# A change to a kernel

A Trainium2 kernel in raw Bass. Each change is traced through the code before it is run; then its result is given, and at the end why.

## The inputs

The reference program's inputs, by name, type and shape:

~~~text
x: float32 [64, 128, 256]
ctx_1024: float32 [64, 128, 256]
L0_xattn_igate_w: float32 [4, 768]
L0_xattn_igate_b: float32 [4]
L0_xattn_fgate_w: float32 [4, 768]
L0_xattn_fgate_b: float32 [4]
L0_xattn_out_w: float32 [256]
L0_ffn_weight: float32 [256, 256]
L1_xattn_Wq: float32 [256, 256]
L1_xattn_Wkv: float32 [256, 512]
L1_ffn_w_gate: float32 [1024, 256]
L1_ffn_w_up: float32 [1024, 256]
L1_ffn_w_down: float32 [256, 1024]
~~~

## The kernel

This version passes the check below. Parts that the changes do not touch are left out, as marked.

~~~python
from contextlib import ExitStack
import concourse.bass as bass
from concourse import mybir
P = 128
B = 64
E = 256
NH = 4
DH = E // NH
EC = E // P
GB = 4
NG = B // GB
INNER = 1024
IC = INNER // P
HEAD_ROOT = 8.0
AUG = DH + 1
VG = E + 2 * NH + NH
BANKS = 8
# ... lines 18 to 21 left out
OFFSET = 1536.0
DEPTH = 4
HALF = IC // 2
HALVED = B - 2
CODE = 8388608.0 + 0x6600
# ... lines 27 to 30 left out
F16 = mybir.dt.float16
BF16 = mybir.dt.bfloat16
U16 = mybir.dt.uint16
STAGES = ("TB", "TC", "DX", "MB", "T1", "QK", "F0", "UA", "TX", "UB", "VG", "T2", "SC", "TA", "GA", "WT", "O")
NEW = {"TX", "VG", "GA", "TA"}
MID = {"TB", "DX", "MB", "QK", "UA", "UB"}
OLD = {"T1", "F0", "T2", "SC", "WT", "O"}
USES = {"KQ": 2, "GT": 1, "TB": 1, "TC": 2, "TX": 2, "UA": 2, "UB": 2, "TA": 1, "GA": 1, "GQ": 1, "MB": 1, "WS": 1, "W0": 1}
def uses(stages):
    return [(s, i) for s in stages for i in range(USES.get(s, GB))]
def stages(*groups):
    return [s for s in STAGES if any(s in g for g in groups)]
FIRST = uses(("TC", "TX", "KQ", "GQ", "VG", "GT", "GA", "TA"))
SECOND = uses(("TB", "TC", "DX", "MB", "QK", "WS", "UA", "TX", "UB", "W0", "VG", "TA", "GA"))
BODY = uses(stages(NEW, MID, OLD))
def body(z):
    return uses(stages(NEW, MID, OLD))
def half(b):
    return ("UA" if b < GB // 2 else "UB"), b % (GB // 2)
class Banks:
    def __init__(self, order, start):
        count = [sum(1 for i in range(start) if i % BANKS == k) for k in range(BANKS)]
        self.at = {}
        self.stages = list(dict.fromkeys(stage for stage, _ in order))
        for i, use in enumerate(order):
# ... lines 56 to 60 left out
class Places:
    def __init__(self, places, count):
        self.at = {}
        self.stages = tuple(places)
# ... lines 65 to 70 left out
    def part(self, *stages):
        some = Places({}, None)
        some.at, some.stages = self.at, stages
# ... lines 74 to 83 left out
def build(nc, x, ctx_in, ig_w, ig_b, fg_w, fg_b, out_w, w0, wq, wkv, w_gate, w_up, w_down, out):
    rows_q = nc.dram_tensor("rows_q", [B, P, E], BF16, kind="Internal").ap()
    with ExitStack() as ctx:
        def sb(name, shape, dt=F32):
            return ctx.enter_context(nc.sbuf_tensor(name, shape, dt))
        def sem(name):
            return ctx.enter_context(nc.semaphore(name))
        banks = ctx.enter_context(nc.psum_tensor("bank", [P, BANKS, 512], F32))
        ps = [banks[:, k, :] for k in range(BANKS)]
        ident = sb("ident", [P, P])
        ident_h = sb("ident_h", [P, P], F16)
        upto = sb("upto", [P, P])
        before = sb("before", [P, P])
# ... lines 97 to 104 left out
        running = sb("running", [P, P])
        below = sb("below", [P, 2])
        magic = sb("magic", [P, 1])
        zero = sb("zero", [P, 4])
        WX = sb("WX", [P, EC, VG])
        WGQ = sb("WGQ", [P, EC, 32])
# ... lines 111 to 113 left out
        GT = sb("GT", [P, EC, E])
        W0T = sb("W0T", [P, EC, E])
        WGU = sb("WGU", [P, EC, 2, INNER], BF16)
        WD = sb("WD", [P, IC, E], F16)
# ... lines 118 to 138 left out
        spl = [sb(f"spl{p}", [P, P], BF16) for p in range(2)]
# ... lines 140 to 147 left out
        am = sb("am", [P, P])
        am_run = sb("am_run", [P, P])
        ncs = sb("ncs", [P, P])
        r1 = sb("r1", [P, P])
        hi_b = sb("hi_b", [P, P], BF16)
        mid_b = sb("mid_b", [P, P], BF16)
        mT = sb("mT", [P, P])
        D = sb("D", [P, GB, NH, P])
        C = sb("C", [P, GB, NH, P])
# ... lines 157 to 236 left out
        am_ready = sem("am_ready")
        sstep = sem("sstep")
        spl_ready = sem("spl_ready")
        m_ready = sem("m_ready")
# ... lines 241 to 245 left out
        FB = 4
        fx = [xg[:, 0, :, :], xg[:, 1, :, :], cg[:, 0, :, :], cg[:, 1, :, :]]
        fn = raw[:, 0:GB, :]
        fr = raw[:, GB:2 * GB, :]
        famax = sb("famax", [P, FB])
        fscale = sb("fscale", [P, FB])
        fs127 = sb("fs127", [P, FB])
        back = sb("back", [P, B, 2])
# ... lines 254 to 256 left out
        fh = [flat(vg[k])[:, 0:INNER + 1] for k in (1, 2)]
        fhr = flat(wtmp).rearrange("p (i n) -> p i n", i=2)
        fhr_low = fhr.bitcast(F16).rearrange("p i (n w) -> p i n w", w=2)[:, :, :, 0]
        fhT = sb("fhT", [P, 2, INNER], F16)
        us_flat = flat(us).bitcast(F16)[:, 0:2 * INNER].rearrange("p (i n) -> p i n", i=2)
        turned = [[s[:, k // 2, k % 2 * HALF * P:(k % 2 + 1) * HALF * P] for k in range(3)] for s in (fhT, us_flat)]
        fw = flat(usq).bitcast(F16)[:, 0:2 * HALF * P].rearrange("p (i n) -> p i n", i=2)
        w_tern = [rows(fqT, E, F16)[:, 0:2, :]]
        halves_turned = flat(fhT).bitcast(U16).rearrange("p (w k t) -> p w k t", w=2, t=P)
        w_half = sb("w_half", [P, 2 * INNER], F16)
        w_words = {n: flat(w_half).bitcast(F16 if n == 3 else BF16) for n in (1, 2, 3)}
        hmax = sb("hmax", [P, FB])
        hinv = sb("hinv", [P, FB])
        hscale = sb("hscale", [P, FB])
        hback = sb("hback", [P, 2 * FB])
        fy = nrm[:, 0:2, :]
        fo = [x1, x2]
        f_in = [sem(f"f_in{p}") for p in range(4)]
        f_out = [sem(f"f_out{p}") for p in range(2)]
# ... lines 276 to 279 left out
        f_q = sem("f_q")
        x_turned = [sem(f"x_turned{s}") for s in range(2)]
        q_out = sem("q_out")
        f_hm = sem("f_hm")
        f_guard = sem("f_guard")
        f_w = sem("f_w")
        h_turned = [sem(f"h_turned{s}") for s in range(3)]
        f_hinv = sem("f_hinv")
        f_hs = sem("f_hs")
# ... lines 289 to 294 stand in the diff
        g_full, g_clear = sem("g_full"), sem("g_clear")
        u_full, u_clear = sem("u_full"), sem("u_clear")
        h_full, h_clear = sem("h_full"), sem("h_clear")
        o_full, o_clear = sem("o_full"), sem("o_clear")
        held = {"dve": sem("held_dve"), "pool": sem("held_pool"), "sp": sem("held_sp")}
        def hold(name, eng, semaphore, value):
            eng.wait_ge(semaphore, value)
            eng.sem_inc(held[name], 1)
        bG, bU, bank_o = 2, 4, [ps[0], ps[1]]
        gate, up = (banks[:, k:k + 2, :].rearrange("p k n -> p (k n)") for k in (bG, bU))
        bank_h = [ps[k].bitcast(F16) for k in (6, 7)]
        x2_last, x3_last = hh, qn
        block = ctx.enter_context(nc.Block())
        def grp(t, g):
            return t[bass.ds(g * GB, GB), :, :].rearrange("b s e -> s b e")
        def schedule(eng, turn):
            turn(Banks(FIRST, 0), 0, None, None, None, None, 0, 0)
            turn(Banks(SECOND, len(FIRST)), 1, 0, None, None, None, 1, 1)
            at = len(FIRST) + len(SECOND)
            for z in range(NG - 2):
                y, w = (z - k if z >= k else None for k in (1, 2))
                turn(Banks(body(z), at), z + 2, z + 1, z, y, w, z % 2, (z + 2) % 3)
                at += len(body(z))
        fore, aft = last_places()
        @block.sync
        def _(sp):
# ... lines 321 to 353 left out
            def weight_turned(n):
                sp.wait_ge(w_whole, n)
                for k in range(2):
                    words = w_words[n][:, k * INNER:(k + 1) * INNER]
# ... lines 358 to 389 left out
            for g in range(4):
                sp.dma_start(fx[g], grp(out, g)).then_inc(f_in[g], 16)
            store(NG - 2)
            def group_out(g):
                sp.wait_ge(f_done, FB * g + FB)
                sp.dma_start(grp(out, g), fo[g % 2][:, :, :]).then_inc(f_out[g % 2], 16)
                if g + 4 < NG:
                    sp.dma_start(fx[g % 4], grp(out, g + 4)).then_inc(f_in[g % 4], 16)
            def product_turned(i):
                hold("sp", sp, f_w, i + 1)
                if i > 2:
                    hold("sp", sp, o_full, i - 2)
                sp.dma_start_transpose(turned[1][i % 3].rearrange("p (c t) -> p c t", c=HALF),
                                       fw[:, i % 2, :]).then_inc(h_turned[i % 3], 16)
            def ffn_block(i):
                if i % 2 == 1 and i + 3 < B:
                    hold("sp", sp, u_full, i + 1)
                    rows_turned(i // 2 + 2)
                if 1 < i < HALVED + 2:
                    product_turned(i - 2)
                if i % FB == 3 and i > 2 * FB:
                    group_out(i // FB - 2)
            for i in range(B):
# ... lines 413 to 416 left out
                if i == 7:
                    sp.wait_ge(x3_ready, GB * NG)
                    sp.dma_start(grp(out, NG - 1), x3_last[:, :, :]).then_inc(x_out, 16)
                if i == FB * (NG - 6):
                    sp.wait_ge(x_out, 16 * NG)
                for g in range(NG - 3, NG):
                    if i == FB * (g - 1):
                        sp.wait_ge(q_out, 16 * (g + 1) + 16)
# ... lines 425 to 431 stand in the diff
            sp.wait_ge(f_last, 16 * FB)
        @block.tensor
        def _(pe):
            pe.wait_ge(consts, 1)
            def keep_awake(o, count):
                for _ in range(count):
                    pe.transpose(o[:, 0:P], ident[:, :], ident[:, :])
            pe.wait_ge(wprep, 1)
            for c in range(EC):
                pe.transpose(ps[6][:, 8 * c:8 * c + 8], grow[:, c * P:(c + 1) * P], ident[0:8, 0:8])
                mm = pe.transpose(ps[6][:, 16 + 8 * c:24 + 8 * c], gsum[:, c * P:(c + 1) * P], ident[0:8, 0:8])
            mm.then_inc(wpe, 1)
            pe.matmul(ps[7][:, 0:1], brow_at[:, :, :].rearrange("o b g -> o (b g)"), ones[0:1, 0:1], start=True, stop=True)
            pe.matmul(ps[7][:, 128:128 + E], ones[0:1, :], orow[:, :], start=True, stop=True).then_inc(wpe, 1)
            def turn(bank, n, m, z, y, w, p, r):
                q = 1 - p
                def open_(stage, i=0):
                    k, value = bank(stage, i)
                    pe.wait_ge(clear[k], value)
                    return ps[k]
                def shut(mm, stage, i=0):
                    mm.then_inc(full[bank(stage, i)[0]], 1)
                def moved(stage, i=0):
                    k, value = bank(stage, i)
                    pe.wait_ge(clear[k], value + 1)
                def gate_rows(o):
                    for i in range(GB // 2):
                        moved("TX", i)
                    for c in range(EC):
                        for b in range(GB):
                            mm = pe.matmul(o[32 * b:32 * b + 32, 3 * P:4 * P], WGQ[:, c, :], qcT[p][:, c, b, :],
                                           start=(c == 0), stop=(c == EC - 1), skip_group_check=True)
                    return mm
                for stage in bank.stages:
                    if stage == "QK":
                        for pair in range(GB // 2):
                            o = [open_("QK", 2 * pair + odd) for odd in range(2)]
                            for i in range(GB):
                                b, c = 2 * pair + i // 2, i % 2
                                mm = [pe.matmul(o[odd][:, i * P:(i + 1) * P],
# ... lines 472 to 474 left out
                            for odd in range(2):
                                shut(mm[odd], "QK", 2 * pair + odd)
                    if stage == "WS":
                        o = open_("WS")
                        pe.wait_ge(wprep, 5)
                        shut(pe.matmul(o[:, 0:4], ones[:, :], part_abs[:, :], start=True, stop=True), "WS")
                    if stage == "W0":
                        pe.wait_ge(tern, 1)
                        o = open_("W0").bitcast(F16)
                        for d in range(4):
                            mm = pe.transpose(o[:, d * P:(d + 1) * P],
                                              w_tern[0][:, d % 2, (d // 2) * P:(d // 2 + 1) * P], ident_h[:, :])
                        shut(mm, "W0")
                    if stage == "DX":
                        pe.wait_ge(spl_ready, m + 1)
# ... lines 490 to 493 left out
                        for b in range(GB):
                            pe.matmul(o[b][:, :], spl[q][tile[b], :], pick[tile[b], :, :],
                                      start=True, stop=False, skip_group_check=True)
                        for h in range(NH):
                            mm = [pe.matmul(o[b][:, h * P:(h + 1) * P], unpick[tile[b], h, :], spl[q][tile[b], :],
                                            start=False, stop=True, skip_group_check=True) for b in range(GB)]
                        for b in range(GB):
                            shut(mm[b], "DX", b)
                    if stage == "TC":
                        pe.wait_ge(c_in[p], 8 * (n - p) + 16)
                        for i in range(GB // 2):
                            o = open_("TC", i)
                            for c in range(EC):
                                for k in range(2):
                                    mm = pe.transpose(o[:, (2 * c + k) * P:(2 * c + k + 1) * P],
                                                      cg[:, p, 2 * i + k, c * P:(c + 1) * P], ident[:, :])
                            shut(mm, "TC", i)
                    if stage == "TX":
                        for i in range(GB // 2):
                            o = open_("TX", i)
                            pe.wait_ge(qn_ready, GB * n + 2 * i + 2)
                            for c in range(EC):
                                for k in range(2):
                                    mm = pe.transpose(o[:, (2 * c + k) * P:(2 * c + k + 1) * P],
                                                      qn[:, 2 * i + k, c * P:(c + 1) * P], ident[:, :])
                            shut(mm, "TX", i)
                    if stage in ("TA", "TB"):
                        rows_at, turned = (0, qcT[p]) if stage == "TA" else (1, qcT[q])
                        o = open_(stage)
                        if isinstance(n, int) and n == 0:
                            moved("GT")
                        for c in range(EC):
                            mm = pe.matmul(o[:, :], GT[:, c, rows_at * P:(rows_at + 1) * P],
                                           turned[:, EC + c, :, :].rearrange("p b t -> p (b t)"),
                                           start=(c == 0), stop=(c == EC - 1))
                        shut(mm, stage)
                    if stage == "KQ":
                        pe.wait_ge(wload[1], 32)
                        for i in range(2):
                            o = open_("KQ", i)
                            for r in range(EC):
                                for c in range(EC):
                                    mm = pe.transpose(o[:, c * E + r * P:c * E + (r + 1) * P],
                                                      w_qk[:, 2 * i + r, c * P:(c + 1) * P], ident[:, :])
                            shut(mm, "KQ", i)
                    if stage == "GT":
                        o = open_("GT")
                        moved("KQ", 0)
                        moved("KQ", 1)
                        for f in range(EC):
                            for c in range(EC):
                                mm = pe.matmul(o[:, f * E:(f + 1) * E], w_qkT[:, 2 + c, f * P:(f + 1) * P],
                                               w_qkT[:, c, :], start=(c == 0), stop=(c == EC - 1))
                        shut(mm, "GT")
# ... lines 548 to 550 left out
                    if stage == "VG":
                        if isinstance(n, int) and n == 0:
                            pe.wait_ge(wload[6], 16)
                        for b in range(GB):
                            o = open_("VG", b)
                            if "TC" in bank.stages:
                                moved("TC", b // 2)
                            elif b == 0:
                                pe.wait_ge(ctx_joined, 2 * n - 2)
                            for c in range(EC):
                                mm = pe.matmul(o[:, 0:VG], qcT[p][:, EC + c, b, :], WX[:, c, :],
                                               start=(c == 0), stop=(c == EC - 1))
                            if b == GB - 1:
                                moved(*(("GQ", 0) if "GQ" in bank.stages else half(b)))
                                mm = pe.transpose(o[:, 3 * P:4 * P], gate_turned[:, :], ident[:, :])
                            shut(mm, "VG", b)
                    if stage == "GA":
                        o = open_("GA")
# ... lines 569 to 573 left out
                        shut(pe.matmul(o[:, P:2 * P], lf, upto[:, :], start=True, stop=True), "GA")
                    if stage == "MB":
                        o = open_("MB")
                        pe.wait_ge(m_ready, m + 1)
                        picked = ident[:, :].rearrange("p (b j) -> p b j", j=32)[:, :, NH:2 * NH]
                        shut(pe.matmul(o[:, 0:16], mT[:, :], picked, start=True, stop=True), "MB")
                    if stage in ("UA", "UB"):
                        for b in range(GB):
# ... lines 582 to 586 left out
                            if b % 2 == 0:
                                moved("QK", b)
                                moved("QK", b + 1)
                            for h in range(NH):
                                mm = pe.matmul(o[:, h * AUG:(h + 1) * AUG], C[:, b, h, :],
                                               vaug[q][:, b, h, :], start=True, stop=True)
                            if b == GB - 1 and n is not None:
                                mm = gate_rows(o)
                            shut(mm, *half(b))
                    if stage in ("T1", "T2"):
                        src = x1 if stage == "T1" else x2_last if z == NG - 1 else x2
                        for b in range(GB):
# ... lines 599 to 603 left out
                            else:
                                moved("F0", b)
                            for c in range(EC):
                                mm = pe.transpose(o[:, c * P:(c + 1) * P], src[:, b, c * P:(c + 1) * P], ident[:, :])
                            shut(mm, stage, b)
                    if stage == "F0":
                        for b in range(GB):
                            o = open_("F0", b)
                            moved("T1", b)
                            for c in range(EC):
                                mm = pe.matmul(o[:, 0:E], x1T[:, b, c * P:(c + 1) * P], W0T[:, c, :],
                                               start=(c == 0), stop=(c == EC - 1))
                            shut(mm, "F0", b)
                    if stage == "SC":
                        for b in range(GB):
                            o = open_("SC", b)
                            moved("T2", b)
                            for c in range(EC):
                                mm = pe.matmul(o[:, 0:P], x2T[:, b, c * P:(c + 1) * P],
                                               keyT[p][:, c, b * P:(b + 1) * P],
                                               start=(c == 0), stop=(c == EC - 1))
                            shut(mm, "SC", b)
                    if stage == "WT":
                        for b in range(GB):
                            o = open_("WT", b)
                            moved("SC", b)
                            shut(pe.transpose(o[:, 0:P], ew[:, b, :], ident[:, :]), "WT", b)
                    if stage == "O":
                        for b in range(GB):
                            o = open_("O", b)
                            moved("WT", b)
# ... lines 635 to 637 left out
            def gate_up(i, s, g):
                pe.wait_ge(x_turned[i // 2 % 2], 16 * (i // 4) + 16)
                for which, (k, clear_k, full_k) in enumerate(((bG, g_clear, g_full), (bU, u_clear, u_full))):
                    pe.wait_ge(clear_k, i + 1)
                    for half in range(2):
                        for c in range(EC):
                            mm = pe.matmul(ps[k + half], fqT[:, i // 2 % 2, c, i % 2 * P:(i % 2 + 1) * P],
                                           WGU[:, c, which, half * 512:(half + 1) * 512],
                                           start=(c == 0), stop=(c == EC - 1))
                    mm.then_inc(full_k, 1)
            def product_rows(i):
# ... lines 649 to 654 stand in the diff
                pe.wait_ge(o_clear, i + 1)
# ... lines 656 to 661 stand in the diff
                                   start=(c == 0), stop=(c == IC - 1))
                mm.then_inc(o_full, 1)
            def last_rows_out(b):
                k, value = aft("O", b)
                pe.wait_ge(clear[k], value + 1)
            turn(fore.part("TB", "DX", "MB", "QK", "T1", "UA", "UB", "F0", "T2", "SC"),
                 None, NG - 1, NG - 2, None, None, 0, NG % 3)
            turn(aft.part("T1", "F0"), None, None, NG - 1, None, None, 1, (NG + 1) % 3)
# ... lines 670 to 677 left out
            for i in range(B):
                if i > 0:
                    gate_up(i, i % FB, i // FB)
# ... lines 681 to 686 left out
                if i >= DEPTH:
                    down(i - DEPTH)
            product_rows(B - 2)
            down(B - 4)
            product_rows(B - 1)
            down(B - 3)
            down(B - 2)
            down(B - 1)
        @block.scalar
        def _(act):
            act.preload_act_table_set("natural_log_exp_and_others")
            act.wait_ge(wpe, 1)
            for c in range(EC):
                act.activation(WGQ[:, c, 0:2 * NH], ps[6][:, 8 * c:8 * c + 8], ACT.Copy, scale=8.0)
                a = act.activation(WX[:, c, E:E + 8], ps[6][:, 16 + 8 * c:24 + 8 * c], ACT.Copy)
            a.then_inc(wcopy, 1)
            act.wait_ge(wpe, 2)
            act.activation(gate_bias[:, :], ps[7][:, 0:1], ACT.Copy)
            act.activation(head_scale[:, :], ps[7][:, 128:128 + E], ACT.Copy, scale=HEAD_ROOT, bias=HEAD_ROOT).then_inc(wcopy, 1)
# ... lines 706 to 721 left out
            def whole_rows(g):
                act.wait_ge(f_r, GB * g + GB)
                act.wait_ge(q_out, 16 * g + 16)
                act.activation(fq[:, :, :], fr, ACT.Copy, bias=-CODE).then_inc(f_q, 1)
# ... lines 726 to 728 left out
            def whole_half(g, k):
                if k == 0:
                    act.wait_ge(f_r, GB * g + GB)
                    act.wait_ge(q_out, 16 * g + 16)
                    act.activation(fq[:, 0:2, :], fr[:, 0:2, :], ACT.Copy, bias=-CODE).then_inc(f_half, 1)
                else:
                    act.wait_ge(f_half, g - NG + 4)
                    act.activation(fq[:, 2:4, :], fr[:, 2:4, :], ACT.Copy, bias=-CODE).then_inc(f_q, 1)
# ... lines 737 to 744 left out
            def filled(bank, stage, i=0):
                k, value = bank(stage, i)
                act.wait_ge(full[k], value)
                return ps[k], clear[k]
# ... lines 749 to 793 left out
            def turn(bank, n, m, z, y, w, p, r):
# ... lines 795 to 805 left out
                def w0_copy():
                    o, done = filled(bank, "W0")
                    act.activation(flat(W0T), o.bitcast(F16)[:, 0:2 * E], ACT.Identity,
                                   scale=mean_abs[:, 0:1]).then_inc(done, 1)
                def weight_words(n):
# ... lines 811 to 818 left out
                    act.activation(dst, src, ACT.Copy, bias=-CODE).then_inc(w_whole, 1)
# ... lines 820 to 836 left out
                if "TC" in bank.stages:
# ... lines 838 to 872 left out
                if "W0" in bank.stages:
# ... lines 874 to 903 left out
                if n is not None:
                    o, done = filled(bank, "GA")
                    act.activation(ncs[:, :], o[:, P:2 * P], ACT.Copy)
                    act.activation(am[:, :], o[:, 0:P], ACT.Copy).then_inc(done, 1)
# ... lines 908 to 932 left out
            def silu(i, s, g):
# ... lines 934 to 936 left out
                act.activation(fsil[:, s % 2, :], gate, ACT.Silu, scale=back[:, i, 0:1]).then_inc(g_clear, 1)
            def last_heads(b):
                o, done = filled(aft, "O", b)
                act.activation(x3_last[:, b, :], o[:, 0:E], ACT.Identity, scale=einv[:, b:b + 1]).then_inc(done, 1)
            def whole_products(i):
                act.wait_ge(f_hr, i + 1)
                if i > 1:
                    act.wait_ge(h_turned[(i - 2) % 3], 16 * ((i - 2) // 3) + 16)
                act.activation(fw[:, i % 2, :], fhr[:, i % 2, HALF * P:], ACT.Copy, bias=-CODE).then_inc(f_w, 1)
            def product_t(i):
# ... lines 947 to 953 stand in the diff
                act.wait_ge(f_hback, i + 1)
                act.wait_ge(o_full, i + 1)
                if i > 1:
                    act.wait_ge(f_done, i - 1)
                act.activation(fy[:, i % 2, :], bank_o[i % 2][:, 0:E], ACT.Identity,
                               scale=hback[:, i % (2 * FB):i % (2 * FB) + 1]).then_inc(o_clear, 1)
            for i in range(B):
                silu(i, i % FB, i // FB)
                if i == 0:
                    act.wait_ge(inved, NG)
                    for b in range(GB):
                        last_heads(b)
                if 1 < i < HALVED + 2:
                    whole_products(i - 2)
                if i > 1:
                    product_t(i - 2)
# ... lines 970 to 982 stand in the diff
            pool.memset(ident_h[:, :], 0.0)
            pool.memset(upto[:, :], 1.0)
            pool.memset(before[:, :], 1.0)
            pool.memset(minus_half[:, :], -0.5)
            pool.memset(magic[:, :], CODE)
            pool.memset(brow_at[:, :, :], 0.0)
            pool.memset(WGQ[:, :, :], 0.0)
            pool.memset(zero[:, :], 0.0)
# ... lines 991 to 1005 left out
            for m in (ident, ident_h):
# ... lines 1007 to 1012 left out
            def power(i, group):
                if i == 3:
                    pool.wait_ge(aggr[3], GB * group + GB)
                    pool.tensor_scalar(ve[3][:, :], mv[3][:, :, 1], LN_EPS, 1.0, ALU.add, ALU.mult).then_inc(veps[3], 1)
                pool.wait_ge(veps[i], group + 1)
                pool.tensor_tensor(rs[i][:, :], ve[i][:, :], minus_half[:, 0:GB], ALU.pow).then_inc(rstd[i], 1)
            def shifts(i, group):
                pool.wait_ge(rstd[i], group + 1)
                pool.tensor_tensor(shift[i][:, :], mv[i][:, :, 0], rs[i][:, :], ALU.mult).then_inc(mean_rstd[i], 1)
                pool.wait_ge(mean_rstd[i], group + 1)
                pool.tensor_tensor(shift[i][:, :], zero[:, 0:GB], shift[i][:, :],
                                   ALU.subtract).then_inc(shift_ready[i], 1)
# ... lines 1025 to 1030 left out
            def scale_heads(bank, b):
                k, value = bank(*half(b))
                pool.wait_ge(clear[k], value + 1)
                pool.tensor_tensor(hh[:, b, :].rearrange("p (h d) -> p h d", h=NH), us[:, b, :, 0:DH],
                                   head_scale[:, :].rearrange("p (h d) -> p h d", h=NH),
                                   ALU.mult).then_inc(h_scaled, 1)
# ... lines 1037 to 1044 left out
            def turn(bank, n, m, z, y, w, p, r):
                if "WS" in bank.stages:
# ... lines 1047 to 1053 left out
                if n is not None and "WS" not in bank.stages:
# ... lines 1055 to 1070 left out
                if n is not None:
                    for b in range(GB):
# ... lines 1073 to 1075 left out
                        pool.tensor_tensor(vaug[p][:, b, :, 0:DH], cg[:, p, b, :].rearrange("p (h d) -> p h d", h=NH),
                                           mean, ALU.subtract).then_inc(vaug_ready, 1)
# ... lines 1078 to 1102 left out
            def last_x3(b):
                k, value = aft("O", b)
                pool.wait_ge(clear[k], value + 1)
                pool.tensor_tensor(x3_last[:, b, :], x3_last[:, b, :], x2_last[:, b, :], ALU.add).then_inc(x3_ready, 1)
            def normalise_row(g, src, b):
                pool.wait_ge(shift_ready[3], g + 1)
                pool.wait_ge(f_r, GB * g)
                pool.tensor_scalar(fn[:, b, :], src[:, b, :], rs[3][:, b:b + 1], shift[3][:, b:b + 1],
                                   ALU.mult, ALU.add).then_inc(f_n, 1)
# ... lines 1112 to 1118 stand in the diff
                                   ALU.mult, ALU.mult).then_inc(f_hback, 1)
            def ffn_round(i):
# ... lines 1121 to 1128 stand in the diff
                if s == 0:
                    pool.wait_ge(f_out[g % 2], 8 * (g - g % 2) + 16)
                    pool.wait_ge(f_in[g % 4], 4 * (g - g % 4) + 16)
                pool.wait_ge(o_clear, i + 3)
                pool.tensor_tensor(fo[g % 2][:, s, :], fy[:, i % 2, :], fx[g % 4][:, s, :], ALU.add).then_inc(f_done, 1)
            for i in range(B):
                if i == 0:
                    last_x3(0)
                    last_x3(1)
                product_scales(i)
                ffn_round(i)
                if i == 0:
                    last_x3(2)
                    last_x3(3)
# ... lines 1143 to 1150 stand in the diff
                dve.sem_inc(clear[k], 1)
            for freed, spare in ((g_clear, 1), (u_clear, 1), (h_clear, 2), (o_clear, 2)):
                dve.sem_inc(freed, spare)
            dve.sem_inc(q_out, 16)
            for p in range(2):
                dve.sem_inc(f_out[p], 16)
            chain = [0]
            def link(ins):
# ... lines 1159 to 1161 left out
            def statistics(i, src, group):
# ... lines 1163 to 1167 left out
                if i < 3:
                    dve.wait_ge(aggr[i], GB * group + GB)
                    dve.tensor_scalar(ve[i][:, :], mv[i][:, :, 1], LN_EPS, 64.0 if i == 0 else 1.0,
                                      ALU.add, ALU.mult).then_inc(veps[i], 1)
# ... lines 1172 to 1177 left out
            def part_sum(n):
                dve.wait_ge(wload[2 + n], 16)
                dve.tensor_reduce(part_abs[:, n:n + 1], w_raw[n], AX.XY, ALU.add,
                                  apply_absolute_value=True).then_inc(wprep, 1)
            def means(bank):
                k, value = bank("WS")
                dve.wait_ge(full[k], value)
                dve.tensor_scalar(mean_abs[:, 0:1], ps[k][:, 0:1], 1.0 / (E * E), Q_EPS, ALU.mult, ALU.max)
                link(dve.tensor_scalar(mean_abs[:, 1:4], ps[k][:, 1:4], 1.0 / (INNER * E), Q_EPS, ALU.mult, ALU.max))
                link(dve.reciprocal(mean_inv[:, :], mean_abs[:, :]))
                dve.sem_inc(means_ready, 1)
                dve.sem_inc(clear[k], 1)
            def ternary_w0():
                link(dve.tensor_scalar(w_raw[0], w_raw[0], mean_inv[:, 0:1], ROUND, ALU.mult, ALU.add))
                link(dve.tensor_scalar(w_raw[0], w_raw[0], ROUND, 1.0, ALU.subtract, ALU.min))
                link(dve.tensor_scalar(w_raw[0], w_raw[0], -1.0, None, ALU.max))
                link(dve.tensor_reduce(w0_mean[:, :], w_raw[0], AX.X, ALU.add, negate=True))
                link(dve.tensor_scalar(w0_mean[:, :], w0_mean[:, :], 1.0 / E, None, ALU.mult))
                for c in range(EC):
                    turned_in = dve.tensor_scalar(w_tern[0][:, c, :], w_raw[0][:, c, :], w0_mean[:, c:c + 1], None,
                                                  ALU.add)
                turned_in.then_inc(tern, 1)
            def clip(n):
                dve.wait_ge(w_round, n)
                dve.tensor_scalar(w_raw[n], w_raw[n], CODE + 1.0, CODE - 1.0, ALU.min, ALU.max).then_inc(tern, 1)
# ... lines 1203 to 1207 left out
            def row_scales(y):
                dve.wait_ge(f_am, GB * y + GB)
                dve.tensor_scalar(fscale[:, :], famax[:, :], Q_EPS, 1.0 / 127.0, ALU.max, ALU.mult).then_inc(f_sc, 1)
                dve.wait_ge(f_sc, 2 * y + 1)
                dve.reciprocal(fs127[:, :], fscale[:, :]).then_inc(f_sc, 1)
            def row_back(y):
                dve.tensor_tensor(back[:, bass.ds(y * GB, GB), :], fscale[:, :].unsqueeze(2).broadcast_to([P, GB, 2]),
                                  mean_abs[:, 1:3].unsqueeze(1).broadcast_to([P, GB, 2]), ALU.mult).then_inc(fsc1, 1)
# ... lines 1216 to 1224 left out
            dve.tensor_tensor(gsum[:, :], grow[:, E:2 * E], grow[:, 2 * E:3 * E], ALU.add).then_inc(wprep, 1)
            dve.wait_ge(consts, 1)
            link(dve.tensor_reduce(row_is[:, :], ident[:, :].rearrange("p (b j) -> p j b", j=32), AX.X, ALU.add))
            link(dve.tensor_reduce(row_of[:, :, :].rearrange("p t h -> p (t h)"),
                                   row_is[:, 0:24].rearrange("p (k r) -> p r k", r=2 * NH), AX.X, ALU.add))
            dve.tensor_reduce(below[:, 0:1], row_is[:, 8:24], AX.X, ALU.add, negate=True)
            dve.tensor_reduce(below[:, 1:2], row_is[:, 16:24], AX.X, ALU.add, negate=True)
            link(dve.tensor_reduce(kind[:, :], row_of[:, :, :], AX.X, ALU.add))
            link(dve.tensor_tensor(keep[:, :], kind[:, 1:2], kind[:, 0:1], ALU.subtract))
            dve.tensor_scalar(running[:, :], ones[:, :], keep[:, 0:1], 3.0e38, ALU.mult, ALU.mult)
            dve.tensor_copy(pick[:, :, :], row_of[:, 0, :].unsqueeze(2).broadcast_to([P, NH, P]))
            link(dve.tensor_scalar(unpick[:, :, :], row_of[:, 1, :].unsqueeze(2).broadcast_to([P, NH, P]), -1.0, None,
                                   ALU.mult))
            dve.sem_inc(ready, 1)
            for n in range(3):
                part_sum(n)
            def filled(bank, stage, i=0):
                k, value = bank(stage, i)
                dve.wait_ge(full[k], value)
                return ps[k], clear[k]
            def moved(bank, stage, i):
                k, value = bank(stage, i)
                dve.wait_ge(clear[k], value + 1)
            def cut_product(bank, m, pair):
                dve.wait_ge(d_cut, GB * m + 2 * pair + 2)
                for odd in range(2):
                    o, done = filled(bank, "QK", 2 * pair + odd)
                    view = [t[:, 2 * pair:2 * pair + 2, odd::2, :] for t in (C, D)]
                    dve.tensor_tensor(view[0], o[:, :].rearrange("p (b h s) -> p b h s", b=2, h=2),
                                      view[1], ALU.mult).then_inc(done, 1)
            def x2_rows(bank, z, dst):
                dve.wait_ge(rstd[1], z + 1)
                for b in range(GB):
                    o, done = filled(bank, "F0", b)
                    dve.scalar_tensor_tensor(out=dst[:, b, :], in0=o[:, 0:E], scalar=rs[1][:, b:b + 1],
                                             in1=x1[:, b, :], op0=ALU.mult, op1=ALU.add).then_inc(done, 1)
            def head_sums(bank, m, q):
                for b in range(GB):
                    moved(bank, *half(b))
                    dve.tensor_reduce(hvar[:, 4 * b:4 * b + 4], usq[:, b, :, :], AX.X, ALU.add).then_inc(u_copied, 1)
                sums = us[:, :, :, DH:AUG].rearrange("p b h o -> p (b h o)")
                dve.scalar_tensor_tensor(out=hn[:, :], in0=sums, scalar=-1.0, in1=sums,
                                         op0=ALU.mult, op1=ALU.max).then_inc(hchain, 1)
# ... lines 1268 to 1270 left out
                dve.tensor_scalar(hn[:, :], he[:, :], NORM_EPS, 1e18, ALU.add, ALU.min).then_inc(hchain, 1)
                dve.wait_ge(hchain, 4 * m + 3)
                dve.scalar_tensor_tensor(out=he[:, :], in0=hn[:, :], scalar=LN_EPS * DH, in1=hn[:, :],
                                         op0=ALU.mult, op1=ALU.mult).then_inc(hchain, 1)
                dve.wait_ge(hchain, 4 * m + 4)
                dve.wait_ge(u_copied, GB * m + GB)
                dve.tensor_tensor(hv[:, :], hvar[:, :], he[:, :], ALU.add).then_inc(h_var, 1)
            def row_maxima(bank, z):
                for b in range(GB):
                    k, value = bank("SC", b)
                    dve.wait_ge(full[k], value)
                    dve.tensor_reduce(rawmax[:, b:b + 1], ps[k][:, 0:P], AX.X, ALU.max,
# ... lines 1283 to 1285 left out
                dve.tensor_tensor(negmax[:, :], rawmax[:, :], rs[2][:, :], ALU.mult).then_inc(maxed, 1)
            def heads_out(m, q):
# ... lines 1288 to 1290 left out
                dve.tensor_tensor(heads, heads, hr[:, :].unsqueeze(2).broadcast_to([P, GB * NH, DH]),
                                  ALU.mult).then_inc(h_out, 1)
                dve.wait_ge(h_out, m + 1)
                dve.tensor_tensor(x1[:, :, :], xg[:, q, :, :], hh[:, :, :], ALU.add).then_inc(x1_ready, 1)
            def inverse(bank, z):
                moved(bank, "SC", GB - 1)
                dve.reciprocal(einv[:, :], esum[:, :]).then_inc(inved, 1)
                dve.wait_ge(inved, z + 1)
            def x3_rows(bank, z, src, dst, batches=range(GB)):
                if 0 < z < NG - 1:
                    dve.wait_ge(x_out, 16 * z)
                for b in batches:
                    o, done = filled(bank, "O", b)
                    dve.scalar_tensor_tensor(out=dst[:, b, :], in0=o[:, 0:E], scalar=einv[:, b:b + 1],
                                             in1=src[:, b, :], op0=ALU.mult, op1=ALU.add).then_inc(done, 1)
                    if b == GB - 1:
                        moved(bank, "O", b)
                        dve.sem_inc(x3_ready, GB)
# ... lines 1309 to 1314 stand in the diff
                if "WS" in bank.stages:
                    part_sum(3)
                if m is not None:
                    cut_product(bank, m, 0)
                    cut_product(bank, m, 1)
                if "WS" in bank.stages:
                    means(bank)
                    ternary_w0()
                if y is not None:
                    statistics(3, x3, y)
                if z is not None:
                    x2_rows(bank, z, x2)
                    moved(bank, "F0", GB - 1)
# ... lines 1328 to 1330 left out
                if "WS" in bank.stages:
# ... lines 1332 to 1338 left out
                if n is not None:
                    moved(bank, "VG", GB - 1)
                    dve.tensor_tensor(gates[:, :, :], vg[r][:, :, E:E + 2 * NH], gate_q[:, :, :], ALU.add).then_inc(gstep, 1)
# ... lines 1342 to 1344 left out
                if n is not None:
                    dve.wait_ge(g_log, n + 1)
                    dve.tensor_tensor(nlf[:, :, 0:24].rearrange("p b (k h) -> p b k h", h=NH),
                                      gneg[:, :, :].unsqueeze(2).broadcast_to(rep),
                                      glog[:, :, :].unsqueeze(2).broadcast_to(rep), ALU.add).then_inc(g_ready, 1)
                if isinstance(n, int) and n == 0:
                    o, _ = filled(bank, "GT")
                    dve.tensor_reduce(gt_mean[:, :], o[:, :].rearrange("p (f e) -> p f e", f=EC), AX.X,
                                      ALU.add).then_inc(gt_centred, 1)
                    dve.wait_ge(gt_centred, 1)
                    dve.tensor_scalar(gt_mean[:, :], gt_mean[:, :], -1.0 / (16.0 * E), None,
# ... lines 1356 to 1378 stand in the diff
                if m is not None:
                    dve.wait_ge(x1_ready, m + 1)
                    statistics(1, x1, m)
            schedule(dve, turn)
            cut_product(fore, NG - 1, 0)
            cut_product(fore, NG - 1, 1)
            statistics(3, x3, NG - 3)
            head_sums(fore, NG - 1, 1)
            x2_rows(fore, NG - 2, x2)
            moved(fore, "F0", GB - 1)
# ... lines 1389 to 1394 left out
            moved(aft, "F0", GB - 1)
# ... lines 1396 to 1414 left out
            def ffn_mul(i):
                g, s = i // FB, i % FB
# ... lines 1417 to 1419 left out
                dve.wait_ge(g_clear, i + 2)
                if i > 1:
                    dve.wait_ge(f_hr, i - 1)
                dve.scalar_tensor_tensor(out=fh[i % 2][:, 0:INNER], in0=up, scalar=back[:, i, 1:2],
                                         in1=fsil[:, i % 2, :], op0=ALU.mult, op1=ALU.mult).then_inc(u_clear, 1)
                dve.wait_ge(u_clear, i + 2)
                if i < 2:
                    dve.wait_ge(f_guard, 2)
                else:
                    dve.wait_ge(f_hback, max(i - 3, 1))
                dve.tensor_reduce(hmax[:, s:s + 1], fh[i % 2], AX.X, ALU.max,
# ... lines 1431 to 1442 stand in the diff
_OUTS = [((64, 128, 256), 'float32')]
def kernel(**inputs):
    import numpy as _np
    import concourse.bacc as _bacc
    from concourse import mybir as _mybir
    from concourse.bass_utils import run_bass_kernel_spmd as _run
    nc = _bacc.Bacc("TRN2", target_bir_lowering=False, num_devices=1)
    arrays, args = {}, []
# ... lines 1451 to 1460 left out
~~~

## The check

Each version is built for the chip and then run in the instruction-level simulator with its race detector on. The run must end, and the outputs must be finite and agree with the reference within bounds. A version can fail by a data race, a semaphore race, a deadlock, NaN or inf, wrong values, a read of memory that it has not written, or a refusal by the build. The simulator fills memory that was never written with NaN and refuses most reads of bytes that still belong to an earlier tile. The race detector takes semaphore waits and drains, with what follows from them, as order. Queue order serves between TensorE's matmuls and transposes, except in the row-tile case below; on another engine it does not order a compute instruction's write after an earlier compute instruction's read, whatever the distance. It also counts as data races, when nothing orders them, two engines on one PSUM bank and 32-partition quadrant, reads included; two matmuls from different row tiles of one tiling mode into one bank and quadrant; and two Pool instructions in which different Q7 cores both read or both write the same 16 partitions, the cores being counted from each operand's start partition. A wait on an engine's compute instruction covers its earlier compute instructions. Most reads of SBUF or PSUM bytes last written under another tensor's name are refused, padding included.

## Change 1, to the kernel above

~~~diff
--- before.py
+++ after.py
@@ -289,6 +289,10 @@
         f_hback = sem("f_hback")
         f_hr = sem("f_hr")
         f_last = sem("f_last")
+        f_high = sem("f_high")
+        h_high = sem("h_high")
+        f_sum = sem("f_sum")
+        f_hs_last = sem("f_hs_last")
         f_half = sem("f_half")
         f_done = sem("f_done")
         fsc1 = sem("fsc1")
@@ -425,7 +429,7 @@
                 ffn_block(i)
             group_out(NG - 2)
             for s in range(FB):
-                sp.wait_ge(f_done, B - FB + s + 1)
+                sp.wait_ge(f_sum, s + 1)
                 sp.dma_start(out[B - FB + s, :, :], fo[(NG - 1) % 2][:, s, :]).then_inc(f_last, 16)
             for p in range(2):
                 sp.wait_ge(f_out[p], 8 * NG + 16 - 16 * p)
@@ -649,6 +653,8 @@
                 pe.wait_ge(f_hr, i + 1)
                 pe.wait_ge(h_clear, i + 1)
                 for c in range(HALF if i < HALVED else IC):
+                    if i == B - 1 and c == HALF:
+                        pe.wait_ge(f_high, 1)
                     mm = pe.transpose(bank_h[i % 2][:, c * P:(c + 1) * P], fhr_low[:, i % 2, c * P:(c + 1) * P], ident_h[:, :])
                 mm.then_inc(h_full, 1)
             def down(i):
@@ -656,6 +662,8 @@
                 o = bank_o[i % 2]
                 pe.wait_ge(h_clear, i + 3)
                 for c in range(IC):
+                    if c == HALF and i == B - 1:
+                        pe.wait_ge(h_high, 1)
                     if c == HALF and i < HALVED:
                         pe.wait_ge(h_turned[i % 3], 16 * (i // 3) + 16)
                     mm = pe.matmul(o[:, 0:E], turned[c // HALF][i % 3][:, c % HALF * P:(c % HALF + 1) * P], WD[:, c, :],
@@ -947,7 +955,7 @@
                 act.wait_ge(h_full, i + 1)
                 if i > 2:
                     act.wait_ge(o_full, i - 2)
-                if i >= HALVED:
+                if HALVED <= i < B - 1:
                     act.activation(turned[1][i % 3], bank_h[i % 2][:, HALF * P:IC * P], ACT.Copy, bias=-OFFSET)
                 act.activation(turned[0][i % 3], bank_h[i % 2][:, 0:HALF * P], ACT.Copy, bias=-OFFSET).then_inc(h_clear, 1)
             def scale_out(i):
@@ -970,13 +978,9 @@
                 if i > DEPTH:
                     scale_out(i - DEPTH - 1)
                 last_rows(i)
-            scale_out(B - 5)
+            scale_out(B - FB - 1)
             product_t(B - 2)
-            scale_out(B - 4)
             product_t(B - 1)
-            scale_out(B - 3)
-            scale_out(B - 2)
-            scale_out(B - 1)
         @block.gpsimd
         def _(pool):
             pool.memset(ident[:, :], 0.0)
@@ -1112,7 +1116,8 @@
             def product_scales(i):
                 s = i % FB
                 pool.wait_ge(f_hinv, i + 1)
-                pool.tensor_scalar(hscale[:, s:s + 1], hinv[:, s:s + 1], 127.0, None, ALU.mult).then_inc(f_hs, 1)
+                if i < B - 1:
+                    pool.tensor_scalar(hscale[:, s:s + 1], hinv[:, s:s + 1], 127.0, None, ALU.mult).then_inc(f_hs, 1)
                 if i >= 2 * FB:
                     pool.wait_ge(o_clear, i - 2 * FB + 3)
                 pool.tensor_scalar(hback[:, i % (2 * FB):i % (2 * FB) + 1], hmax[:, s:s + 1], mean_abs[:, 3:4], 1.0 / 127.0,
@@ -1121,8 +1126,12 @@
                 if i > 1:
                     pool.wait_ge(h_full, i - 1)
                     pool.wait_ge(f_w, i - 1)
-                pool.wait_ge(f_hs, i + 1)
-                pool.tensor_scalar(fhr[:, i % 2, :], fh[i % 2][:, 0:INNER], hscale[:, i % FB:i % FB + 1], CODE,
+                if i < B - 1:
+                    pool.wait_ge(f_hs, i + 1)
+                else:
+                    pool.wait_ge(f_hs_last, 1)
+                low = INNER if i < B - 1 else HALF * P
+                pool.tensor_scalar(fhr[:, i % 2, 0:low], fh[i % 2][:, 0:low], hscale[:, i % FB:i % FB + 1], CODE,
                                    ALU.mult, ALU.add).then_inc(f_hr, 1)
             def ffn_out(i):
                 g, s = i // FB, i % FB
@@ -1143,8 +1152,7 @@
                 if i > DEPTH:
                     ffn_out(i - DEPTH - 1)
                 last_rows(i)
-            for i in range(B - DEPTH - 1, B):
-                ffn_out(i)
+            ffn_out(B - FB - 1)
         @block.vector
         def _(dve):
             for k in range(BANKS):
@@ -1309,6 +1317,21 @@
             def turn(bank, n, m, z, y, w, p, r):
                 q = 1 - p
                 rep = [P, GB, 6, NH]
+                def running_maxima():
+                    moved(bank, "GA", 0)
+                    dve.tensor_tensor_scan(out=am_run[:, :], data0=running[:, :], data1=am[:, :], initial=-3.0e38,
+                                           op0=ALU.min, op1=ALU.max).then_inc(am_ready, 1)
+                    dve.wait_ge(am_ready, n + 1)
+                    dve.tensor_copy(hi_b[:, :], am_run[:, :]).then_inc(sstep, 1)
+                    dve.wait_ge(sstep, 3 * n + 1)
+                    dve.scalar_tensor_tensor(out=r1[:, :], in0=hi_b[:, :], scalar=below[:, 0:1],
+                                             in1=am_run[:, :], op0=ALU.mult, op1=ALU.add).then_inc(sstep, 1)
+                    dve.wait_ge(sstep, 3 * n + 2)
+                    dve.tensor_copy(mid_b[:, :], r1[:, :]).then_inc(sstep, 1)
+                    dve.wait_ge(sstep, 3 * n + 3)
+                    dve.scalar_tensor_tensor(out=spl[p][:, :], in0=mid_b[:, :], scalar=below[:, 1:2],
+                                             in1=r1[:, :], op0=ALU.mult, op1=ALU.add).then_inc(spl_ready, 1)
+                    dve.tensor_tensor(mT[:, :], ncs[:, :], am_run[:, :], ALU.subtract).then_inc(m_ready, 1)
                 if n is not None and not (isinstance(n, int) and n == 0):
                     dve.wait_ge(x_in[p], 8 * (n - p) + 16)
                     statistics(0, xg[:, p, :, :], n)
@@ -1356,23 +1379,12 @@
                                       ALU.mult).then_inc(gt_centred, 1)
                 if z is not None:
                     row_maxima(bank, z)
+                if n is not None and "WS" in bank.stages:
+                    running_maxima()
                 if m is not None:
                     heads_out(m, q)
-                if n is not None:
-                    moved(bank, "GA", 0)
-                    dve.tensor_tensor_scan(out=am_run[:, :], data0=running[:, :], data1=am[:, :], initial=-3.0e38,
-                                           op0=ALU.min, op1=ALU.max).then_inc(am_ready, 1)
-                    dve.wait_ge(am_ready, n + 1)
-                    dve.tensor_copy(hi_b[:, :], am_run[:, :]).then_inc(sstep, 1)
-                    dve.wait_ge(sstep, 3 * n + 1)
-                    dve.scalar_tensor_tensor(out=r1[:, :], in0=hi_b[:, :], scalar=below[:, 0:1],
-                                             in1=am_run[:, :], op0=ALU.mult, op1=ALU.add).then_inc(sstep, 1)
-                    dve.wait_ge(sstep, 3 * n + 2)
-                    dve.tensor_copy(mid_b[:, :], r1[:, :]).then_inc(sstep, 1)
-                    dve.wait_ge(sstep, 3 * n + 3)
-                    dve.scalar_tensor_tensor(out=spl[p][:, :], in0=mid_b[:, :], scalar=below[:, 1:2],
-                                             in1=r1[:, :], op0=ALU.mult, op1=ALU.add).then_inc(spl_ready, 1)
-                    dve.tensor_tensor(mT[:, :], ncs[:, :], am_run[:, :], ALU.subtract).then_inc(m_ready, 1)
+                if n is not None and "WS" not in bank.stages:
+                    running_maxima()
                 if z is not None:
                     inverse(bank, z)
                     x3_rows(bank, z, x2, x3)
@@ -1431,12 +1443,45 @@
                                   apply_absolute_value=True).then_inc(f_hm, 1)
                 dve.wait_ge(f_hm, i + 1)
                 dve.reciprocal(hinv[:, s:s + 1], hmax[:, s:s + 1]).then_inc(f_hinv, 1)
+            def last_round():
+                i, s = B - 1, FB - 1
+                dve.wait_ge(f_hinv, i + 1)
+                dve.tensor_scalar(hscale[:, s:s + 1], hinv[:, s:s + 1], 127.0, None, ALU.mult).then_inc(f_hs_last, 1)
+                dve.wait_ge(f_hs_last, 1)
+                dve.wait_ge(h_full, i - 1)
+                dve.wait_ge(f_w, i - 1)
+                dve.tensor_scalar(fhr[:, i % 2, HALF * P:], fh[i % 2][:, HALF * P:INNER], hscale[:, s:s + 1], CODE,
+                                  ALU.mult, ALU.add).then_inc(f_high, 1)
+            def last_high():
+                i = B - 1
+                dve.wait_ge(h_full, i + 1)
+                dve.wait_ge(o_full, i - 2)
+                dve.tensor_scalar(turned[1][i % 3], bank_h[i % 2][:, HALF * P:IC * P], OFFSET, None,
+                                  ALU.subtract).then_inc(h_high, 1)
+            def last_out(b):
+                g, i = NG - 1, B - FB + b
+                if b == 0:
+                    dve.wait_ge(f_out[g % 2], 8 * (g - g % 2) + 16)
+                    dve.wait_ge(f_in[g % 4], 4 * (g - g % 4) + 16)
+                dve.wait_ge(f_hback, i + 1)
+                dve.wait_ge(o_clear, B - FB + 2)
+                dve.wait_ge(o_full, i + 1)
+                dve.scalar_tensor_tensor(out=fo[g % 2][:, b, :], in0=bank_o[i % 2][:, 0:E],
+                                         scalar=hback[:, i % (2 * FB):i % (2 * FB) + 1], in1=fx[g % 4][:, b, :],
+                                         op0=ALU.mult, op1=ALU.add).then_inc(o_clear, 1)
+                dve.wait_ge(o_clear, i + 3)
+                dve.sem_inc(f_sum, 1)
             for k in range(2):
                 dve.memset(fh[k][:, INNER:INNER + 1], Q_EPS).then_inc(f_guard, 1)
             inverse(aft, NG - 1)
             for i in range(B):
                 ffn_mul(i)
                 last_rows(i)
+            last_round()
+            last_out(0)
+            last_high()
+            for b in range(1, FB):
+                last_out(b)
 _INS = ['x', 'ctx_1024', 'L0_xattn_igate_w', 'L0_xattn_igate_b', 'L0_xattn_fgate_w', 'L0_xattn_fgate_b',
         'L0_xattn_out_w', 'L0_ffn_weight', 'L1_xattn_Wq', 'L1_xattn_Wkv', 'L1_ffn_w_gate', 'L1_ffn_w_up',
         'L1_ffn_w_down']
~~~

### Trace

1. Hunks in order.
- New semaphores f_high, h_high, f_sum, f_hs_last.
- SP final stores wait on f_sum instead of f_done.
- PE product_rows(63) waits f_high before chunk 4; down(63) waits h_high before chunk 4.
- ACT product_t no longer copies the high half for i=63; ACT tail drops scale_out(60..63).
- Pool skips hscale for i=63; ffn_round(63) waits f_hs_last and writes only fhr[:,1,0:512]; Pool tail drops ffn_out(60..63).
- DVE: running_maxima() extracted, moved before heads_out in the "WS" turn only.
- DVE tail: last_round, last_out(0), last_high, last_out(1..3); touches hscale, fhr, bank_h[1]=ps[7], turned[1][0], bank_o, fo[1], fx[3], hback.

2. Constants: B=64, FB=4, HALF=4, HALVED=62, NG=16, DEPTH=4. scale_out(B-FB-1)=scale_out(59), the same as B-5. Preloads: h_clear 2, o_clear 2, f_out 16.

3. last_round, write of hscale[:,3]. The earlier reader is ffn_round(59) on Pool, which raised f_hr to 60. ffn_mul(63) has `dve.wait_ge(f_hr, i - 1)` = 62, so that read is done. The source hinv[:,3] is covered by `wait_ge(f_hinv, 64)`. Both later readers wait f_hs_last ≥ 1. f_hs now ends at 63 and its last wait is 63 (i=62). Counts agree.

4. last_round, write of fhr[:,1,512:]. The earlier reader is whole_products(61) (f_w 62); the waits are `h_full, i - 1` = 62 and `f_w, i - 1` = 62. The earlier writer ffn_round(61) is under f_hr 62. Pool writes the disjoint columns 0:512. PE reads the low half after f_hr 64 and chunks 4..7 after f_high 1. fh[1] was written by DVE itself under `u_clear, i + 2`. No gap here.

5. last_out and bank_o. For b=0, i=60, bank_o[0]: `o_full` 61 means down(60) is done. The next PE write of bank_o[0] is down(62), which waits `o_clear, i + 1` = 63. o_clear is 2+60 = 62 after ACT's scale_out(59). last_out waits `o_clear, B - FB + 2` = 62 before it increments, so DVE's increments 63..66 follow all of ACT's. down(62) needs 63 (last_out(0)), down(63) needs 64 (last_out(1)). Pool's ffn_out(59) waits 62, product_scales(63) waits 58. Each value has one source increment; the semaphore is unambiguous. ACT's last read of ps[1] (scale_out(59)) precedes DVE's read in last_out(1) through the same wait.

6. last_out operands. One PSUM tensor input, an SBUF pointer scalar hback[:, i%8], SBUF in1, fp32: legal, of the form of x3_rows. hback slots 4..7 are under `f_hback, i + 1`. fo[1]: `f_out[1]` ≥ 8·14+16 = 128 = 16 preload + 7 stores (g=1..13). fx[3]: `f_in[3]` ≥ 4·12+16 = 64, four loads. f_sum is raised by a sequencer increment, but after `wait_ge(o_clear, i + 3)` = 63..66, which is the completion of the write. SP's group_out(14) waits f_done 60, reached by ffn_out(59). Sound.

7. Deadlock in the tail? PE order: product_rows(62), down(60), product_rows(63), down(61), down(62), down(63). DVE: last_round (h_full 62, reached in the loop), last_out(0) needs down(60) (h_clear 63, o_clear 61), last_high needs product_rows(63), which needs f_high (given), f_hr 64 and h_clear 64 (product_t(61), in ACT's loop). last_out(1) needs down(61); down(62) needs h_clear 65 (product_t(62)); down(63) needs h_clear 66, o_clear 64, h_high. product_t(63) waits h_full 64, o_full 61. Every wait is fed by an earlier point of its own or another engine; no cycle.

8. last_high, write of turned[1][63%3=0]. The earlier reader is down(60), covered by `o_full, i - 2` = 61; the earlier DMA transpose of i=60 was waited on by down(60) through h_turned. The reader down(63) waits h_high at c=4. Subtracting OFFSET equals ACT's bias=-OFFSET. The write side holds.

9. last_high, read of bank_h[1] = ps[7] as F16. Does anything keep it apart from ACT's product_t(63)?
- ACT: `act.wait_ge(h_full, i + 1)` = 64, `act.wait_ge(o_full, i - 2)` = 61, then reads `bank_h[1][:, 0:HALF * P]` and raises h_clear to 66.
- DVE: `dve.wait_ge(h_full, i + 1)` = 64, `dve.wait_ge(o_full, i - 2)` = 61, then reads `bank_h[1][:, HALF * P:IC * P]`.
- 1024 F16 columns are 2048 bytes, exactly one bank: bytes 0..1023 for ACT, 1024..2047 for DVE, all 128 partitions, all four quadrants.
- The Trainium skill, "PSUM — Partial Sum Buffer", states that two engines on one bank and quadrant collide, ScalarE read with VectorE read included, even at disjoint columns; the check counts this as a data race.
- ACT before DVE? DVE's waits before last_high are f_hinv, f_hs_last, h_full 64, f_w 62, f_out, f_in, f_hback 61, o_clear 62/63, o_full 61. h_full 64 comes from product_rows(63), which knew only h_clear 64 (product_t(61)). o_clear 62 covers ACT up to scale_out(59), which stands before product_t(62) and (63). None reaches h_clear 66.
- DVE before ACT? ACT never waits on h_high, and product_t(63) is its last printed call; o_full 61 and h_full 64 both precede last_high.
- The body of last_rows is left out, but those calls precede both reads in their queues and cannot join them.
Both reads are released by the same h_full increment with no order either way: a PSUM bank conflict on ps[7].

10. running_maxima in the "WS" turn (n=1, m=0). It now runs before heads_out(0). It overwrites am_run, hi_b, r1, mid_b, mT and spl[1]. `moved(bank, "GA", 0)` follows PE's GA, which comes after DX and MB in SECOND, so PE's reads of mT and spl are covered. Turn 0's DVE read of am_run (the mT subtract) is covered through m_ready, waited on by MB before GA. am_ready and sstep counts are unchanged. A deadlock would need GA to depend on heads_out(0); the printed PE waits for VG, TA and GA show none, and lines 569 to 573 are left out. Other turns keep their order.

11. Removed blocks. scale_out(60..63) carried f_hback, o_full and f_done waits; the first two are repeated in last_out, the third guarded fy, unused now. ffn_out(60) carried the f_out and f_in waits, repeated for b=0. SP's closing waits on f_out and f_last are untouched.

12. Weighing. New operands are legal, no new memory is allocated, counts agree and no cycle appears. The one fault is step 9: ACT and DVE read bank 7 with no semaphore path between them, on every schedule, since the detector goes by waits. The forecast is a data race at last_high against product_t(63).

Verdict before the run: it fails with a data race (chance of passing: 6 in 100).

### Result

The version failed with a data race.

~~~text
PsumBankConflict: PSUM bank conflict (core 0): DVE READ(bank) and the earlier Activation READ(bank) both use PSUM bank 7, partitions 0-31, and nothing orders them: the earlier instruction is Activation instruction #1240 and engine DVE is only synchronized with Activation instructions through #1237.
Prior Instruction I-8463 : ACT Activation wait:S[o_full]>=61 out=[dt.float16@fhT_set:[[2048, 128], [1, 512]]] in=[dt.float16@bank_set+7168:[[8192, 128], [1, 512]], -1536, 1, 0] func=ActivationFunctionType.Copy  update:S[h_clear]++1
Current Instruction I-12917 : DVE TensorScalarPtr wait:S[o_full]>=61 out=[dt.float16@us_set:[[2080, 128], [1, 512]]] in=[dt.float16@bank_set+7680:[[8192, 128], [1, 512]], 1536] op0=AluOpType.subtract reverse0=False op1=AluOpType.bypass reverse1=False apply_transpose=False is_tensor_scalar_addr=False is_scalar_tensor_tensor=False is_tensor_tensor_scan=False negate_second_output=False  update:S[h_high]++1
~~~

## Trying a fix

Step 9 found this. Activation I-8463, `product_t(63)`, reads bank 7 at +7168; DVE I-12917, `last_high`, reads it at +7680. Both wait `o_full` 61. Activation #1240 lies beyond the synchronized #1237. `last_high` must wait for the `h_clear` increment that I-8463 carries.

~~~diff
--- before.py
+++ after.py
@@ -1457,4 +1457,5 @@
                 dve.wait_ge(h_full, i + 1)
                 dve.wait_ge(o_full, i - 2)
+                dve.wait_ge(h_clear, i + 3)
                 dve.tensor_scalar(turned[1][i % 3], bank_h[i % 2][:, HALF * P:IC * P], OFFSET, None,
                                   ALU.subtract).then_inc(h_high, 1)
~~~

`h_clear` starts at 2 and gains one from each of 64 `product_t` calls, so `i + 3` = 66 is reached only when `product_t(63)` has finished reading. That call needs `h_full` 64 and `o_full` 61, neither dependent on `last_high`, so no cycle arises. `down(63)` still finds both of its feeds. The bank has no later user. The remaining risk is a second fault in the tail that the first one hid. Chance of passing: 92 in 100.

The patched version passed the check.

The run confirms that `dve.wait_ge(h_clear, i + 3)` closes the conflict and that no second fault follows in the simulator; the patched version was not run on a chip. The patch cures the fault with just the order that one bank requires. It gives up the overlap of the two reads of bank 7; the rest of the change stays. By the printed waits, `product_t(63)` could instead wait for `h_high`, which was not run.

## Why change 1 failed

The deciding rule is in the Trainium skill, "PSUM — Partial Sum Buffer": two engines that access one bank and quadrant at once collide, read against read and disjoint columns included. Before the change, ACT read both halves of `bank_h[i % 2]` itself in `product_t(63)`, so no second engine read the bank.

A chip would be harmed where the reads overlap: the skill reports a collision error and wrong read data (not run).

The trace in hindsight. The forecast was right. Step 9 decided it, and it holds: pair, bank and cause match the message. The sync point #1237 is `scale_out(59)`, as the step argued: `product_t(62)` has two activations and `product_t(63)` one, which gives #1240. Step 10 rested in part on left-out GA lines; step 9 named the left-out `last_rows` but did not rest on it, since those calls precede both reads. The patched version differs from the failing one by a single wait and keeps every other line of the change. Its pass agrees with steps 3 to 6, 8, 10 and 11 for the simulator, though no run tested one of those hunks alone. For step 7 it shows that the tail ends with the added wait.

To carry over. When part of a PSUM evacuation moves to a second engine, compute the bank of each part: disjoint columns of one bank and quadrant still need a semaphore order between the two engines, direct or through other engines, unless the parts lie in separate banks or quadrants.
